# A change to a kernel

A Trainium2 kernel in raw Bass for eight cores. Each change is traced through the code before it is run; then its result is given, and at the end why.

## The inputs

The reference program's inputs, by name, type and shape, before any split over the cores:

~~~text
L0_attn_hidden_states: float32 [8, 2048, 1024]
L0_attn_ln1_g: float32 [1024]
L0_attn_ln1_b: float32 [1024]
L0_attn_ln2_g: float32 [1024]
L0_attn_ln2_b: float32 [1024]
L0_attn_q_U: float32 [1024, 16, 48]
L0_attn_q_V: float32 [16, 48, 64]
L0_attn_q_b: float32 [16, 64]
L0_attn_k_U: float32 [1024, 16, 48]
L0_attn_k_V: float32 [16, 48, 64]
L0_attn_k_b: float32 [16, 64]
L0_attn_v_U: float32 [1024, 16, 48]
L0_attn_v_V: float32 [16, 48, 64]
L0_attn_v_b: float32 [16, 64]
L0_attn_out_U: float32 [1024, 768]
L0_attn_out_V: float32 [768, 1024]
L0_attn_out_b: float32 [1024]
L0_attn_fc1_U: float32 [1024, 512]
L0_attn_fc1_V: float32 [512, 4096]
L0_attn_fc1_b: float32 [4096]
L0_attn_fc2_U: float32 [4096, 512]
L0_attn_fc2_V: float32 [512, 1024]
L0_attn_fc2_b: float32 [1024]
L0_ffn_W_r: float32 [1024, 1024]
L0_ffn_W_k: float32 [1024, 1024]
L0_ffn_W_v: float32 [1024, 1024]
L0_ffn_mu_r: float32 [1024]
L0_ffn_mu_k: float32 [1024]
~~~

## The kernel

This version passes the check below. Parts that the changes do not touch are left out, as marked.

~~~python
import numpy as np
from contextlib import ExitStack
import concourse.bass as bass
import concourse.mybir as mybir
from concourse.bass_utils import run_bass_kernel_spmd
F32 = mybir.dt.float32
BF16 = mybir.dt.bfloat16
AF = mybir.ActivationFunctionType
ALU = mybir.AluOpType
D = 1024
T = 2048
CH = 8
# ... lines 13 to 16 left out
NM = 6
# ... lines 18 to 20 left out
TB = 512
NT = 16
# ... lines 23 to 30 left out
def feat_chunks(A):
    A = np.ascontiguousarray(_f32(A))
    C, X = A.shape
    return np.ascontiguousarray(A.reshape(C // 128, 128, X).transpose(1, 0, 2).reshape(128, -1))
# ... lines 35 to 45 left out
def prep_host(inputs):
# ... lines 47 to 84 left out
    f1V = _f32(inputs["L0_attn_fc1_V"])
    g["fc1V"] = np.ascontiguousarray(
        f1V.reshape(4, 128, 4, 1024).transpose(1, 2, 0, 3).reshape(128, -1))
# ... lines 88 to 90 left out
    def add(name, arr):
        arr = _f32(arr)
        reg[name] = sum(c.shape[1] for c in cols)
        cols.append(arr)
# ... lines 95 to 108 left out
    def addb(name, arr):
        breg[name] = sum(c.shape[1] for c in bcols)
        bcols.append(_f32(arr))
# ... lines 112 to 146 left out
def build_program(host):
    nc = bass.Bass("TRN2", target_bir_lowering=False)
    es = ExitStack()
    def sem(name):
        return es.enter_context(nc.semaphore(name))
# ... lines 152 to 190 left out
    def at(name, cols, dtype, kb):
        return place(name, cols, dtype, R + int(kb * K))
    X = at("X", NT * D, F32, 0)
    f0, f3 = Ffn(), Ffn()
    wk0, wr0, wv0 = at("wk0", CH * D, BF16, 72), at("wr0", CH * D, BF16, 88), at("wv0", CH * D, BF16, 104)
    f0.zT = [at("zTa%d" % i, CH * TB, BF16, 120 + 8 * i) for i in range(2)]
    f0.XR = [at("XRa%d" % i, CH * TB, BF16, 136 + 8 * i) for i in range(2)]
    f0.XK = at("XKa", CH * TB, BF16, 152)
    f0.KA = at("KAa", CH * TB, BF16, 160)
    f0.krl = [at("krla%d" % i, 1024, BF16, 168 + 2 * i) for i in range(2)]
    f0.rt = [at("rta%d" % i, 1024, BF16, 172 + 2 * i) for i in range(2)]
    f0.tt = [at("tta%d" % i, 1024, F32, (176, 180, 192)[i]) for i in range(3)]
    zt = [at("zt%d" % i, D, BF16, 184 + 2 * i) for i in range(4)]
    x1T = [at("x1T%d" % b, CH * TB, BF16, (64, 0, 8, 16)[b]) for b in range(NB)]
    QK = [at("QK%d" % i, 2 * T, BF16, (24, 32, 128, 176)[i]) for i in range(4)]
    QS = [at("QS%d" % j, 2 * TB, BF16, 144 + 2 * j) for j in range(NB)]
    CN = [at("CN%d" % b, 6 * TB, BF16, (40, 48, 56, 160)[b]) for b in range(NB)]
    cs = [at("cs%d" % b, TB, BF16, (46, 54, 62, 166)[b]) for b in range(NB)]
    vU = at("vU", 2 * CH * VC, BF16, 72)
    qU = [at("qU%d" % i, 1024, BF16, (84.5, 184, 186)[i]) for i in range(3)]
    Wk = [at("Wk%d" % i, CH * 384, BF16, (120, 188)[i]) for i in range(2)]
    VA = [at("VA%d" % i, NT * 512, BF16, 88 + 16 * i) for i in range(2)]
    kUT = [at("kUT%d" % p, D, BF16, (126, 142, 128, 130, 126, 142, 194, 174)[p]) for p in range(NP)]
    kbB, qVP = at("kbB", NP * 128, BF16, 132), at("qVP", 2 * NM * 128, BF16, 120)
    kVT, qVTb = at("kVT", 1024, BF16, 136), at("qVTb", 1024, BF16, 138)
    Gs, vVT = at("Gs", 1024, BF16, 140), at("vVT", 1024, BF16, 194)
    AT = [at("AT%d" % i, 1024, BF16, 152 + 2 * i) for i in range(4)]
    ctt = [at("ctt%d" % i, TB, F32, 168 + 2 * i) for i in range(2)]
    cb = [at("cb%d" % i, TB, BF16, 172 + i) for i in range(2)]
    Wo = at("Wo", 6 * D, BF16, 0)
    oU = at("oU", CH * 768, BF16, 88)
    AoT = at("AoT", 6 * 768, BF16, 72)
    oB = at("oB", 6 * 128, BF16, 174)
# ... lines 224 to 243 stand in the diff
    f3.rt = [at("rtb%d" % i, 1024, BF16, 116 + 2 * i) for i in range(2)]
    f3.tt = [at("ttb%d" % i, 1024, F32, (8, 80)[i]) for i in range(2)]
    f0.x = lambda t: X[:, D * t:D * (t + 1)]
    f3.x = lambda t: S[t][:, :]
    f0.wk = lambda c, dk: wk0[:, 2048 * (dk // 2) + 256 * c + 128 * (dk % 2):][:, 0:128]
    f0.wr = lambda c: wr0[:, D * c:D * (c + 1)]
    f0.wv = lambda c: wv0[:, D * c:D * (c + 1)]
    f3.wk = lambda c, dk: wk3[dk // 4][:, 2048 * (dk // 2 % 2) + 256 * c + 128 * (dk % 2):][:, 0:128]
    f3.wr = lambda c: wr3[c // 4][:, D * (c % 4):D * (c % 4 + 1)]
    f3.wv = lambda c: wv3[c // 4][:, D * (c % 4):D * (c % 4 + 1)]
    with ExitStack() as ps:
        DB = [ps.enter_context(nc.psum_tensor("db%d" % i, [128, 2 * TB], F32)) for i in range(4)]
    with ExitStack() as ps:
        PT = [ps.enter_context(nc.psum_tensor("pt%d" % i, [128, 4 * TB], BF16)) for i in range(4)]
    with ExitStack() as ps:
        SD = ps.enter_context(nc.psum_tensor("sd", [128, 5 * TB], F32))
        CT = ps.enter_context(nc.psum_tensor("ct", [128, TB], F32))
        UB = [ps.enter_context(nc.psum_tensor("ub%d" % i, [128, TB], F32)) for i in range(2)]
    def scol(name, j=0):
        off = sreg[name] + j
        return csts[:, off:off + 1]
    nc.const_aps.register(F32, 0.0, scol("zero"))
    nc.const_aps.register(F32, 1.0, scol("one"))
    def bsl(name, j0, n):
        off = breg[name] + j0
        return bcst[:, off:off + n]
    def c3(t, n=TB):
        return t[:, :].rearrange("p (c t) -> p c t", t=n)
    def rows4(ap, b):
        return ap[TB * b:TB * (b + 1), :].rearrange("(k p) d -> p k d", p=128)
    d_const, d_bconst = sem("d_const"), sem("d_bconst")
    d_x = [sem("d_x%d" % t) for t in range(7)]
    d_wk = [sem("d_wkp%d" % p) for p in range(4)]
    d_wr, d_wv = sem("d_wr"), sem("d_wv")
    d_sp = [sem("d_sp%d" % b) for b in range(NB)]
    d_tr = [sem("d_tr%d" % i) for i in range(4)]
    d_hV = sem("d_hV")
    d_vU = [sem("d_vU%d" % i) for i in range(2)]
    d_qU = [sem("d_qU%d" % i) for i in range(3)]
    d_ku = [sem("d_ku%d" % p) for p in range(4)]
    d_sh = [sem("d_sh%d" % j) for j in range(NB)]
    d_oU, d_oV = sem("d_oU"), sem("d_oV")
    d_pk = [sem("d_pk%d" % b) for b in range(NB)]
    d_s = d_ku + d_qU + [sem("d_s%d" % t) for t in range(7, NT)]
    reloaded = [48 if t < 7 else 16 for t in range(NT)]
# ... lines 289 to 295 stand in the diff
    F0.z = sem("f0_z")
    def pe_k(pe, F, f, b, p):
        if p == 0:
            pe.wait_ge(F.xk, b + 1)
        if b:
            pe.wait_ge(F.sig if p % 2 == 0 else F.kv, 4 * (b - 1) + 3 + p // 2)
        for h in range(2):
            dk = 2 * p + h
            for c in range(CH):
                m = pe.matmul(DB[p][:, TB * h:TB * (h + 1)], f.wk(c, dk),
                              f.XK[:, TB * c:TB * (c + 1)], start=c == 0, stop=c == CH - 1)
        m.then_inc(F.k, 1)
    def pe_r(pe, F, f, b, t):
        if t == 0:
            pe.wait_ge(F.xr, b + 1)
        if t < 2:
            pe.wait_ge(F.relu, 4 * b + 1 + 2 * t)
        else:
            pe.wait_ge(F.sig, 4 * b + t - 1)
        XR = f.XR[b % 2]
        for c in range(CH):
            for h in range(2):
                m = pe.matmul(DB[2 * t % 4][:, TB * h:TB * (h + 1)],
                              XR[:, TB * c + 128 * t:TB * c + 128 * (t + 1)],
                              f.wr(c)[:, TB * h:TB * (h + 1)], start=c == 0, stop=c == CH - 1)
        m.then_inc(F.r, 1)
    def pe_v(pe, F, f, b, t):
        if t == 0:
# ... lines 324 to 378 left out
    def dve_mix_k(dve, F, f, b, kv=None):
        m0 = MIX * b
        Z, XK, XR = c3(f.zT[b % 2]), c3(f.XK), c3(f.XR[b % 2])
# ... lines 382 to 385 left out
        dve.tensor_tensor(XR[:, :, 1:TB], Z[:, :, 1:TB], Z[:, :, 0:TB - 1],
                          ALU.subtract).then_inc(F.mx, 1)
        m = dve.tensor_tensor(XR[:, :, 0:1], Z[:, :, 0:1], h0, ALU.subtract).then_inc(F.mx, 1)
# ... lines 389 to 395 left out
        for c in range(CH):
            m = dve.tensor_scalar(XK[:, c, :], XR[:, c, :], scol("muk", c), None, ALU.mult)
# ... lines 398 to 404 left out
    def dve_mix_r(dve, F, f, b, kv=None):
        m0 = MIX * b + 12
        Z, XR = c3(f.zT[b % 2]), c3(f.XR[b % 2])
        h0 = halo[b % 2][:, :].rearrange("p (c o) -> p c o", o=1)
        for c in range(CH):
            dve.tensor_scalar(XR[:, c, :], XR[:, c, :], scol("mur", c), None,
# ... lines 411 to 413 left out
        dve.tensor_tensor(XR[:, :, 1:TB], XR[:, :, 1:TB], Z[:, :, 0:TB - 1],
                          ALU.add)._wait_ge(F.mx, m0 + 8).then_inc(F.mx, 1)
        dve.tensor_tensor(XR[:, :, 0:1], XR[:, :, 0:1], h0,
                          ALU.add)._wait_ge(F.mx, m0 + 9).then_inc(F.xr, 1)
    groups = [("A", 1), ("A", 2), ("B", 0), ("A", 3), ("B", 1), ("B", 2), ("B", 3)]
# ... lines 419 to 429 left out
    def act_sd_a(act, b, k=None):
        if b == 0:
            act_sd(act, F0, mvA, sdA, k, k + 1, k + 1)
        else:
            act_sd(act, F0, mvA, sdA, 4 * b, 4 * b + 4, 4 * (group("A", b) + 2))
# ... lines 435 to 479 left out
    def act_z(act, kind, b, ks):
        g = group(kind, b)
        rs, nm, t0 = (rsA, nmA, 0) if kind == "A" else (rzB, nnB, 16)
        for k in ks:
# ... lines 484 to 488 left out
            if kind == "A":
# ... lines 490 to 494 left out
    def sp_tr(sp, kind, b):
        g = group(kind, b)
        dst = c3(f0.zT[b % 2] if kind == "A" else x1T[b])
        if kind == "A" and b >= 2:
# ... lines 499 to 512 left out
    def sp_phase0(sp):
# ... lines 514 to 516 left out
        sp_tr(sp, "A", 1)
        sp_x(sp, 2)
        sp_x(sp, 3)
        for b in range(NB - 1):
            if b + 2 < NB:
                sp_tr(sp, "A", b + 2)
# ... lines 523 to 526 left out
    def pe_phase0(pe):
# ... lines 528 to 534 left out
        for b in range(NB):
# ... lines 536 to 548 left out
            for t in range(4):
                if b == NB - 1 and t == 1:
                    pe.wait_ge(u_ev, len(early))
                pe_v(pe, F0, f0, b, t)
    def act_phase0(act):
# ... lines 554 to 558 left out
        for b in range(NB):
            for p in range(4):
                act_relu(act, F0, f0, b, p)
            if b < NB - 1:
# ... lines 563 to 565 left out
                act_z(act, "A", b + 1, range(4))
# ... lines 567 to 584 left out
    def dve_phase0(dve):
# ... lines 586 to 608 left out
        for k in range(4):
            dve.wait_ge(d_tr[k], 16 * (group("A", 1) + 1))
# ... lines 611 to 613 left out
        for b in range(1, NB - 1):
# ... lines 615 to 623 left out
            for k in range(4):
                dve.wait_ge(d_tr[k], 16 * (group("A", b + 1) + 1))
# ... lines 626 to 633 left out
            if p == 2:
                dve_stats_b(dve, b - 1, 3)
        dve_rs_b(dve, b - 1)
        for i, u in enumerate(early):
            dve_unit(dve, u)
            if i in (3, 8):
                dve_aff1(dve, i // 8)
        dve_aff1(dve, b - 1)
        for t in range(4):
            dve_kv(dve, F0, f0, b, t)
            if t == 3:
                dve_beta(dve, 0)
            if t:
                dve_stats_b(dve, b, t - 1)
        for u in prelude[:2]:
            dve_unit(dve, u)
        dve_stats_b(dve, NB - 1, 3)
        for u in prelude[2:4]:
            dve_unit(dve, u)
        dve_rs_b(dve, NB - 1)
        for u in prelude[4:]:
            dve_unit(dve, u)
    F0.hz = sem("f0_hz")
    STEPS = 20
    def step_of(p, j, n):
        return STEPS * p + j * (j + 1) + n
    early = [("G", 0), ("G", 1), ("kb",), ("Wk", 0, 0), ("Wk", 0, 1), ("cc",)] + [
# ... lines 661 to 667 stand in the diff
        return {"Q": CH, "K": CH, "V": CH, "W": 6, "ob": 6, "bo": 6, "fb": 4}.get(u[0], 1)
    def cost(u):
        return {"V": 392, "Wk": 512, "A": 512, "ob": 400, "bo": 512, "fb": 800}.get(u[0], 512) + 6.0
    def room(g, ratio):
        j = [j for j in range(NB) if g % STEPS >= j * (j + 1)][-1]
        n = g % STEPS - j * (j + 1)
        cols = 1024 if n < 2 * j else 896 if n == 2 * j else 384
        return ratio * (4 * cols + 210.0) - (2 * cols + 500.0)
    def fill(jobs, first, last, ratio):
        long, short = ([x for x in jobs if (matmuls(x[2]) == 1) == k] for k in (False, True))
        left, cur, i = 0.0, None, 0
        for g in range(first, last + 1):
            left += room(g, ratio(g))
            tail = min([x for x in short if x[0] <= g], key=lambda x: x[1], default=None)
            if tail and left < cost(tail[2]) and g < tail[1]:
                tail = None
            if tail:
                left -= cost(tail[2])
            while left > 0 or (cur and due <= g) or any(x[1] <= g for x in long):
                if cur is None:
                    ready = [x for x in long if x[0] <= g]
                    if not ready:
                        left = 0.0
                        break
                    x = min(ready, key=lambda x: x[1])
                    long.remove(x)
                    cur, due, i = x[2], x[1], 0
                n = matmuls(cur) - i
                if due > g:
                    n = min(n, max(1, round(left / cost(cur))))
                slots[g].append((cur, i, i + n))
                i += n
                left -= n * cost(cur)
                if i == matmuls(cur):
                    assert g <= due, (cur, g, due)
                    cur = None
            if tail:
                assert g <= tail[1], (tail, g)
                short.remove(tail)
                slots[g].append((tail[2], 0, 1))
        assert not long and not short and cur is None, (long, short, cur)
    def chunk_jobs(m):
        since = (0, 11, STEPS, 2 * STEPS, 3 * STEPS, 4 * STEPS)[m]
        first = (0, 1, 2, 4, 5, 6)[m]
        return [(since, step_of(first, j, 0) - 3, (kind, m, j)) for j in range(NB) for kind in "KQ"]
    fill([(0, 1, u) for u in block_units(1)], 0, 1, lambda g: 5.0)
    fill([(2, 5, u) for u in block_units(2)], 2, 5, lambda g: 2.6)
    fill([(6, 11, u) for u in block_units(3)], 6, 11, lambda g: 1.75)
    jobs = [j for m in range(1, NM) for j in chunk_jobs(m)]
    jobs += [(STEPS + 2 * (2 * p + h - 8), STEPS + 2 * (2 * p + h - 8) + 3, ("Wk", p, h))
# ... lines 718 to 727 stand in the diff
    starts = [(u, True, True) for u in early + prelude] + [
        (u, i == 0, n == matmuls(u)) for s in slots for u, i, n in s]
    on_bank, opened = [None, None], None
    for u, first, last in starts:
        if first:
            if opened is not None:
                k = 1 - unit_bank[opened]
            else:
                k = min(range(2), key=lambda k: unit_no.get(on_bank[k], -1))
            unit_bank[u], unit_prev[u] = k, on_bank[k]
            on_bank[k] = u
            if not last:
                opened = u
        if last:
            unit_no[u] = len(unit_no)
            if opened == u:
                opened = None
    NU = len(unit_no)
    u_pe, u_ev = sem("u_pe"), sem("u_ev")
    a_qk, a_exp, a_msk, a_av = sem("a_qk"), sem("a_exp"), sem("a_msk"), sem("a_av")
    c_tr, c_rc, c_mu, c_n = sem("c_tr"), sem("c_rc"), sem("c_mu"), sem("c_n")
    v_one, v_kb, v_b, v_w, v_sc = sem("v_one"), sem("v_kb"), sem("v_b"), sem("v_w"), sem("v_sc")
    f_b2, f_g2 = sem("f_b2"), sem("f_g2")
    def done(*u):
        return unit_no[u] + 1
    def merged_for(n):
        return (1, 2, 3, 5, 6, 7)[n]
    def pe_unit(pe, u, i0=0, i1=None):
# ... lines 756 to 759 left out
        if i0 == 0:
            if unit_prev[u]:
                pe.wait_ge(u_ev, done(*unit_prev[u]))
# ... lines 763 to 785 left out
        elif kind == "Wk":
            p = u[1]
            if u[2] == 0:
                pe.wait_ge(d_ku[p % 4], 16 * (p // 4 + 1))
                if p == 0:
                    pe.wait_ge(u_ev, done("G", 1))
# ... lines 792 to 795 left out
        elif kind in ("Q", "K"):
# ... lines 797 to 799 left out
            if kind == "K":
                if j == 0 and i0 == 0:
                    pe.wait_ge(u_ev, done("Wk", merged_for(n_), 1))
# ... lines 803 to 821 left out
        elif kind == "A":
            jc = u[1]
            if jc == 0 and u[2] == 0:
                pe.wait_ge(d_oU, 96)
# ... lines 826 to 831 left out
        elif kind == "ob":
# ... lines 833 to 837 left out
        elif kind == "fb":
            if i0 == 0:
                pe.wait_ge(d_f1U, 64)
# ... lines 841 to 848 left out
        elif kind == "bo":
            if u[1] == 0 and i0 == 0:
                pe.wait_ge(d_oV, 96)
                pe.wait_ge(u_ev, done("ob"))
# ... lines 853 to 865 left out
    def dve_unit(dve, u):
# ... lines 867 to 887 left out
        elif kind in ("Q", "K"):
# ... lines 889 to 893 left out
            else:
                if n == 0 and j == 0:
                    dve.wait_ge(u_ev, done("kb"))
# ... lines 897 to 907 left out
        elif kind == "A":
# ... lines 909 to 911 left out
        elif kind == "ob":
            m = dve.tensor_copy(oB[:, :].rearrange("p (j e) -> p j e", e=128),
                                bank[:, 0:6].unsqueeze(2).to_broadcast([128, 6, 128]))
        elif kind == "fb":
            m = dve.tensor_copy(pbias[:, :], bank[:, 0:4])
        elif kind == "bo":
# ... lines 918 to 923 left out
        m._wait_ge(u_pe, g + 1).then_inc(u_ev, 1)
        if kind == "fb":
# ... lines 926 to 929 left out
    def dve_beta(dve, g):
        dve.wait_ge(u_ev, done("Wk", 4 * g + 3, 1))
        v4 = vU[:, CH * VC * g:CH * VC * (g + 1)].rearrange("p (c h e) -> p c h e", h=8, e=RQ + 1)
        dve.tensor_copy(v4[:, :, :, RQ], WB[g][:, :].rearrange("p (c h) -> p c h", h=8))._wait_ge(
            d_vU[g], 64 if g else 16).then_inc(v_b, 1)
    def va4(g, j):
        return VA[g][:, 2048 * j:2048 * (j + 1)].rearrange("p (t e) -> p t e", e=32)
    def act_w(act, g, j):
        v4 = va4(g, j)[:, :, HQ]
        act.activation(v4, v4, AF.Exp, scale=0.125)._wait_ge(
            u_ev, done("V", g, 4 * j + 3)).then_inc(v_w, 1)
# ... lines 941 to 964 left out
    def pe_qk(pe, p, j, i):
# ... lines 966 to 982 left out
        m.then_inc(a_qk, 1)
    def act_exp(act, p, j, i):
# ... lines 985 to 987 left out
        if split(q):
            for s in range(2):
# ... lines 990 to 992 left out
                if s == 0:
                    m._wait_ge(a_qk, q + 1)
        else:
            b0 = TB * sd_bank(q, 0)
            act.activation(c3(AT[q % 4])[:, :, off:TB],
                           SD[:, b0:b0 + 2 * TB].rearrange("p (s t) -> p s t", t=TB)[:, :, off:TB],
                           AF.Exp, scale=0.125)._wait_ge(a_qk, q + 1).then_inc(a_exp, 1)
# ... lines 1000 to 1042 left out
    def pieces(p):
        out = []
        for q in range(4):
            r0 = 96 * p + HQ * q
            n = min(HQ, 128 - r0 % 128)
            out.append((q, 0, r0, n))
            if n < HQ:
                out.append((q, n, r0 + n, HQ - n))
# ... lines 1051 to 1059 left out
    def head_rows(n):
        out, r = [], 128 * n
        while r < 128 * (n + 1):
            k = min(RQ - r % RQ, 128 * (n + 1) - r)
            out.append((r // RQ, r % RQ, r % 128, k))
            r += k
        return out
    def moves(n):
        return sum(len(head_rows(i)) for i in range(n))
    def sp_shift(sp, n, j):
        sp.wait_ge(u_ev, max(done("Q", n, j), done("K", n, j)))
        if n == 0 and j == 0:
            for b in (1, 2):
                sp.wait_ge(d_sp[b], 16)
                sp.wait_ge(F0.z, 4 * group("B", b) + 4)
        if n == 2 and j == 0:
            sp.wait_ge(F0.add, 16)
        if n >= 3 and j == 0:
            sp.wait_ge(a_qk, 40 * (head_rows(n)[-1][0] // 2 - 3))
        for h, i, r, k in head_rows(n):
            q0 = 64 * (h % 2) + i
            sp.dma_start(
                QK[h // 2 % 4][q0:q0 + k, :].rearrange("p (a t) -> p a t", a=2)[:, :, TB * j:TB * (j + 1)],
                QS[j][r:r + k, :].rearrange("p (a t) -> p a t", a=2)).then_inc(d_sh[j], 16)
    def sp_phase1(sp):
        for g in range(STEPS * NP + NORM):
            for u, i0, i1 in slots[g] if g < STEPS * NP else []:
                if u[0] == "Q" and i1 == CH:
                    sp_shift(sp, u[1], u[2])
            for k in range(32):
# ... lines 1090 to 1096 stand in the diff
                for n in range(2 * (j + 1)):
                    yield p, j, n
    def pe_phase1(pe):
        for u in prelude:
            pe_unit(pe, u)
        before = None
        for p, j, n in steps():
            pe_qk(pe, p, j, 2 * n)
            pe_qk(pe, p, j, 2 * n + 1)
            for u, i0, i1 in slots[step_of(p, j, n)]:
                pe_unit(pe, u, i0, i1)
            if before:
                pe_av(pe, before[0], before[1], 2 * before[2])
                pe_av(pe, before[0], before[1], 2 * before[2] + 1)
            before = (p, j, n)
        pe_av(pe, before[0], before[1], 2 * before[2])
        pe_av(pe, before[0], before[1], 2 * before[2] + 1)
    v_end = {u[1:]: g for g, s in enumerate(slots) for u, i0, i1 in s if u[0] == "V" and i1 == CH}
    def weighed(g, lag):
        return [(u[0], u[1] // 4) for u, e in v_end.items() if u[1] % 4 == 3 and e + lag[u[0]] == g]
    def act_phase1(act):
        for p, j, n in steps():
            g = step_of(p, j, n)
            for v in weighed(g, (1, 99999)):
                act_w(act, *v)
            act_exp(act, p, j, 2 * n)
            act_exp(act, p, j, 2 * n + 1)
            for v in weighed(g, (99999, 1)):
                act_w(act, *v)
    def dve_ends(dve, g):
        for k in range(32):
            if last_step[k] + INV == g:
                dve_inv(dve, k)
    def dve_norms(dve, g):
        for k in range(32):
            if last_step[k] + NORM == g:
                dve_norm(dve, k)
    v_first = min(g for g, s in enumerate(slots) for u, i0, i1 in s if u[:2] == ("V", 1))
    def dve_phase1(dve):
        for p, j, n in steps():
            g = step_of(p, j, n)
            for u, i0, i1 in slots[g]:
                if i1 == matmuls(u):
                    dve_unit(dve, u)
            dve_ends(dve, g)
            for v in ([(0, 0)] if g == 0 else weighed(g, (1, 99999))):
                dve_w(dve, *v, 0)
                dve_w(dve, *v, 1)
            if g == v_first - 1:
                dve_beta(dve, 1)
            if g == 3:
                dve_aff1(dve, NB - 1)
            dve_mask(dve, p, j, 2 * n)
            dve_mask(dve, p, j, 2 * n + 1)
            for i in range(2):
# ... lines 1152 to 1159 stand in the diff
    def pool_kut(pool, p):
        pool.dma_start(kUT[p][:, :], dram["kUT"][:, D * p:D * (p + 1)]).then_inc(d_ku[p % 4], 16)
    def pool_qu(pool, n):
        if n >= 3:
            pool.wait_ge(u_pe, done("Q", n - 3, NB - 1))
        pool.dma_start(qU[n % 3][:, :], dram["qU"][:, 1024 * n:1024 * (n + 1)]).then_inc(d_qU[n % 3], 16)
    def pool_vu(pool, g, i=None):
        w0, n = CH * VC * g, CH * VC
        sl = slice(w0, w0 + n) if i is None else slice(w0 + n // 4 * i, w0 + n // 4 * (i + 1))
        pool.dma_start(vU[:, sl], dram["vU"][:, sl]).then_inc(d_vU[g], 16)
    def act_va(act, g):
        act.wait_ge(d_bconst, 16)
        v4 = VA[g][:, :].rearrange("p (t e) -> p t e", e=32)
        act.activation(v4[:, :, HQ:32],
                       bsl("vpad", 0, 32 - HQ).unsqueeze(1).to_broadcast([128, 256, 32 - HQ]),
                       AF.Identity)._wait_ge(F0.r if g == 0 else F0.v, 16).then_inc(v_one, 1)
    def pool_phase0(pool):
        pool.wait_ge(d_x[1], 16)
        for p in range(4):
            pool.dma_start(wk0[:, 2048 * p:2048 * (p + 1)],
                           dram["wkT"][:, 2048 * p:2048 * (p + 1)]).then_inc(d_wk[p], 16)
        for i in range(2):
            pool.dma_start(wr0[:, 4096 * i:4096 * (i + 1)],
                           dram["wrT"][:, 4096 * i:4096 * (i + 1)]).then_inc(d_wr, 16)
        pool.dma_start(X[:, 4 * D:8 * D].rearrange("p (k d) -> p k d", d=D),
                       rows4(x_in, 1)).then_inc(d_x[4], 16)
        for i in range(2):
# ... lines 1187 to 1189 left out
        for b in range(NB):
            for t in range(4):
                if b == 2 and t == 0:
                    pool.wait_ge(F0.r, 12)
                    for k in range(4):
                        pool.wait_ge(d_tr[k], 16 * (group("A", 3) + 1))
# ... lines 1196 to 1216 left out
    def pool_at(pool, p, i):
        pool.wait_ge(a_qk, 40 * p + i)
    def pool_f1v(pool, q, i):
        pool.dma_start(f1V[q][:, 1024 * i:1024 * (i + 1)],
                       dram["fc1V"][:, 4096 * q + 1024 * i:4096 * q + 1024 * (i + 1)]).then_inc(d_f1V[q], 16)
    def pool_phase1(pool):
# ... lines 1223 to 1227 left out
        for n in (1, 2):
            pool_at(pool, 0, 4 + 8 * (n - 1))
            pool_qu(pool, n)
        for p in range(4, 8):
            pool_at(pool, 0, 18 + 4 * (p - 4))
            pool_kut(pool, p)
        for i in range(4):
            pool_at(pool, 1, 4 + 6 * i)
            pool_vu(pool, 1, i)
        pool_at(pool, 1, 30)
        pool.dma_start(bo_bc[:, :], dram["outb_row"].partition_broadcast(128)).then_inc(d_bconst, 16)
        pool.dma_start(fb_bc[:, :], dram["fc2b_row"].partition_broadcast(128)).then_inc(d_bconst, 16)
        for n in range(3, NM):
            pool_qu(pool, n)
            if n == 4:
                pool.wait_ge(u_pe, done("Wk", 7, 1))
                pool.dma_start(vVT[:, :], dram["vVT"]).then_inc(d_hV, 16)
        pool.wait_ge(a_av, 160)
        for i in range(6):
            pool_at(pool, 4, 4 + 2 * i)
            pool.dma_start(oU[:, 1024 * i:1024 * (i + 1)],
                           dram["outU"][:, 1024 * i:1024 * (i + 1)]).then_inc(d_oU, 16)
        for jc in range(2):
            pool_at(pool, 4, 16 + 2 * jc)
            pool.dma_start(oVp[jc][:, :], dram["outV"][:, D * jc:D * (jc + 1)]).then_inc(d_oV, 16)
        for i in range(4):
            pool_at(pool, 4, 20 + 2 * i)
            pool.dma_start(f1U[:, 1024 * i:1024 * (i + 1)],
                           dram["fc1U"][:, 1024 * i:1024 * (i + 1)]).then_inc(d_f1U, 16)
        pool.wait_ge(u_pe, done("Q", NM - 1, 0))
        for jc in range(2, 6):
# ... lines 1259 to 1270 stand in the diff
    m_p2a, m_p2d, m_op, m_o, m_fb = sem("m_p2a"), sem("m_p2d"), sem("m_op"), sem("m_o"), sem("m_fb")
    first_jobs = ([("OP", t) for t in range(8)] + [("F", 0, 0), ("F", 0, 1)]
                  + [("OP", t) for t in range(8, 12)] + [("F", 1, 0), ("F", 1, 1)]
                  + [("OP", t) for t in range(12, 16)] + [("F", 2, 0), ("F", 2, 1)])
    def mlp_jobs():
        for b in range(NB):
            yield ("H", b, 0)
            yield ("H", b, 1)
            if b:
                yield ("O", b - 1, 0)
                yield ("O", b - 1, 1)
            for i in range(16):
                yield ("A", b, i)
                if i + 2 < 16:
                    if b and i in (1, 2):
                        yield ("O", b - 1, i + 1)
                    yield ("H", b, i + 2)
            if b == 0:
                yield ("F", 3, 0)
                yield ("F", 3, 1)
    job_db, job_prev, in_db = {}, {}, [None] * 4
    for n, u in enumerate(first_jobs):
        job_db[u], job_prev[u] = n % 4, in_db[n % 4]
        in_db[n % 4] = u
    n = 0
    acc_prev = in_db[2:4]
    for u in mlp_jobs():
        if u[0] != "A":
# ... lines 1299 to 1312 left out
    def pe_job(pe, u):
        if job_prev[u]:
            pe.wait_ge(*job_out(job_prev[u]))
        elif u[0] == "OP":
# ... lines 1317 to 1320 left out
            if u[1] == 3:
                pe.wait_ge(u_ev, NU)
        bank, kind = DB[job_db[u]], u[0]
        if kind == "OP":
# ... lines 1325 to 1328 left out
            if t == 0:
                pe.wait_ge(u_ev, NU)
# ... lines 1331 to 1337 left out
        elif kind == "F":
# ... lines 1339 to 1344 left out
            for h in range(2):
                pc = 2 * u[2] + h
                for c in range(CH):
                    m = pe.matmul(bank[:, TB * h:TB * (h + 1)],
                                  f1U[:, 512 * c + 128 * pc:512 * c + 128 * (pc + 1)],
                                  x2T[b % 2][:, TB * c:TB * (c + 1)], start=c == 0, stop=c == CH - 1)
            m.then_inc(m_f, 1)
        elif kind == "H":
# ... lines 1353 to 1357 left out
            for e in range(2):
                ic = 2 * i + e
                for pc in range(4):
                    m = pe.matmul(bank[:, TB * e:TB * (e + 1)],
                                  f1V[ic // 8][:, 1024 * pc + 128 * (ic % 8):1024 * pc + 128 * (ic % 8 + 1)],
                                  P1[b][:, TB * pc:TB * (pc + 1)], start=pc == 0, stop=pc == 3)
            m.then_inc(m_h, 1)
        else:
            b, t = u[1], u[2]
            if t == 0:
                pe.wait_ge(m_p2a, b + 1)
                pe.wait_ge(m_p2d, b + 1)
                if b == 0:
                    pe.wait_ge(d_f2V, 64)
            for p2 in range(4):
                for h in range(2):
                    m = pe.matmul(bank[:, TB * h:TB * (h + 1)],
                                  P2[:, TB * p2 + 128 * t:TB * p2 + 128 * (t + 1)],
                                  f2V[:, D * p2 + TB * h:D * p2 + TB * (h + 1)],
                                  start=p2 == 0, stop=p2 == 3)
            m.then_inc(m_op, 1)
    def pe_acc(pe, b, i):
        if i == 0:
            if b == 0:
                pe.wait_ge(*job_out(acc_prev[0]))
                pe.wait_ge(*job_out(acc_prev[1]))
            else:
# ... lines 1385 to 1391 stand in the diff
            for p2 in range(4):
                m = pe.matmul(DB[2 + p2 // 2][:, TB * (p2 % 2):TB * (p2 % 2 + 1)],
                              f2U[ic // 8][:, 512 * (ic % 8) + 128 * p2:512 * (ic % 8) + 128 * (p2 + 1)],
                              HM[i % 4][:, TB * e:TB * (e + 1)], start=ic == 0, stop=ic == 31)
        m.then_inc(m_a, 1)
    def pe_phase2(pe):
        for u in first_jobs:
            pe_job(pe, u)
        for u in mlp_jobs():
            if u[0] == "A":
                pe_acc(pe, u[1], u[2])
            else:
                pe_job(pe, u)
        for i in range(2):
            pe.wait_ge(d_wk[i], 32)
        for p in range(2):
            pe.wait_ge(*job_out(in_db[p]))
            pe_k(pe, F3, f3, 0, p)
        for t in range(4):
            pe_job(pe, ("O", NB - 1, t))
        for p in range(2, 4):
            pe.wait_ge(m_o, 13 + p)
            pe_k(pe, F3, f3, 0, p)
    def act_zu(act, n, wait, t, rs, nm):
        if n >= 4:
            act.wait_ge(d_tu[n % 4], 16 * (n // 4))
        elif n >= 2:
# ... lines 1419 to 1444 left out
    def act_phase2(act):
        act_op_sd(act, 0)
        for t in range(NT):
# ... lines 1448 to 1450 left out
            if t == NT - 1:
                act_p1(act, 2, [0])
            act_zu(act, t, (o_nm, t + 1), t, rsC, nmC)
            if border:
                act_p1(act, t // 4 - 1, [1] if t == NT - 1 else [0, 1])
                if t + 1 < NT:
                    act_op_sd(act, t + 1)
        for b in range(NB):
            for i in range(16):
# ... lines 1460 to 1462 left out
                if b == 3 and i in (6, 7, 8, 9):
                    act_zu(act, NT + i - 6, (F3.nm, 1), i - 6, rsD, nmD)
# ... lines 1465 to 1468 left out
    def dve_hs(dve, t):
        if t == 0:
            dve.wait_ge(u_ev, done("bo", 1))
        dve.scalar_tensor_tensor(S[t][:, :], S[t][:, :], rzB[:, t:t + 1], bo_bc[:, :], ALU.mult,
                                 ALU.add)._wait_ge(d_s[t], reloaded[t]).then_inc(o_hs, 1)
    def dve_op(dve, t):
        dve.wait_ge(o_hs, t + 1)
        dve.scalar_tensor_tensor(S[t][:, :], DB[job_db[("OP", t)]][:, :], nnB[:, t:t + 1],
                                 S[t][:, :], ALU.add, ALU.add)._wait_ge(o_pe, t + 1).then_inc(o_h, 1)
        for k in range(2):
            dve.bn_stats(st6[:, 12 * (t % 4) + 6 * k:12 * (t % 4) + 6 * k + 6],
                         S[t][:, TB * k:TB * (k + 1)])._wait_ge(o_h, t + 1).then_inc(o_bn, 1)
        dve.bn_aggr(mvC[:, 2 * t:2 * t + 2], st6[:, 12 * (t % 4):12 * (t % 4) + 12])._wait_ge(
            o_bn, 2 * t + 2).then_inc(o_ag, 1)
    def dve_op_rs(dve, t):
        dve.reciprocal(rsC[:, t:t + 1], sdC[:, t:t + 1])._wait_ge(o_sd, t + 1).then_inc(o_rs, 1)
        dve.scalar_tensor_tensor(nmC[:, t:t + 1], mvC[:, 2 * t:2 * t + 1], -1.0, rsC[:, t:t + 1],
                                 ALU.mult, ALU.mult)._wait_ge(o_rs, t + 1).then_inc(o_nm, 1)
    def dve_out(dve, b, t):
        n = 4 * b + t
        dve.wait_ge(m_fb, n + 1)
        dve.tensor_tensor(S[n][:, :], DB[job_db[("O", b, t)]][:, :], S[n][:, :],
                          ALU.add)._wait_ge(m_op, n + 1).then_inc(m_o, 1)
    def dve_stats_d(dve, b):
        for t in range(4 * b, 4 * b + 4):
            dve.wait_ge(m_o, t + 1)
            dve_bn(dve, F3, S[t][:, :], mvD[:, 2 * t:2 * t + 2], t, t % 4)
    def dve_phase2(dve):
        for t in range(NT):
            dve_op(dve, t)
            if t and t not in (8, 12):
# ... lines 1500 to 1508 stand in the diff
                    dve_out(dve, b - 1, t)
                dve_stats_d(dve, b - 1)
            if b == 3:
                dve_rs(dve, F3, mvD, sdD, rsD, nmD, 0, 12)
                for i in range(4):
                    dve.wait_ge(d_tu[i], 16 * 5)
                dve.wait_ge(m_h, 56)
                dve.memset(halo[0][:, :], 0.0).then_inc(F3.hz, 1)
                dve.wait_ge(F3.hz, 1)
                dve.wait_ge(m_a, 52)
                dve_mix_k(dve, F3, f3, 0)
                dve_mix_r(dve, F3, f3, 0)
            dve.tensor_copy(P2[:, 2 * TB:4 * TB], DB[3][:, :])._wait_ge(
                m_a, 16 * (b + 1)).then_inc(m_p2d, 1)
        for t in range(4):
            dve_out(dve, NB - 1, t)
            if t % 2 == 0:
# ... lines 1526 to 1536 stand in the diff
    def sp_zu(sp, n, dst):
        sp.wait_ge(o_z, n + 1)
        sp.dma_start_transpose(dst, zu[n % 4][:, :]).then_inc(d_tu[n % 4], 16)
    def sp_phase2(sp):
# ... lines 1541 to 1546 stand in the diff
        sp.wait_ge(m_h, 52)
        for k in range(4):
            sp_zu(sp, NT + k, c3(f3.zT[0])[:, :, 128 * k:128 * (k + 1)])
    def pool_acc(pool, b):
        for t in range(4 * b, 4 * b + 4):
            pool.wait_ge(o_z, t + 1)
            pool.dma_start(S[t][:, :], xs[128 * t:128 * (t + 1), :],
                           accum_op=ALU.add).then_inc(d_acc[b], 16)
    def pool_f2u(pool, q):
        pool.wait_ge(o_pe, 4 * q + 4)
# ... lines 1557 to 1575 stand in the diff
        for i in range(4):
            pool.dma_start(f2V[:, D * i:D * (i + 1)], dram["fc2V"][:, D * i:D * (i + 1)]).then_inc(d_f2V, 16)
        for b in range(NB):
            pool_acc(pool, b)
        for t in range(NT):
            pool.wait_ge(d_acc[t // 4], 64)
            pool.tensor_tensor(S[t][:, :], S[t][:, :], fb_bc[:, :], ALU.add).then_inc(m_fb, 1)
        pool.wait_ge(m_f, 8)
        for i in range(2):
            pool.dma_start(wk3[i][:, :], dram["wkT"][:, 4 * D * i:4 * D * (i + 1)]).then_inc(d_wk[i], 16)
        pool.wait_ge(m_h, 32)
        for i in range(2):
            pool.dma_start(wr3[i][:, :], dram["wrT"][:, 4 * D * i:4 * D * (i + 1)]).then_inc(d_wr, 16)
        pool.wait_ge(m_h, 64)
        for i in range(2):
            pool.dma_start(wv3[i][:, :], dram["wvT"][:, 4 * D * i:4 * D * (i + 1)]).then_inc(d_wv, 16)
    e_v, e_kv, e_add = sem("e_v"), sem("e_kv"), sem("e_add")
    def pe_v_last(pe):
        pe.wait_ge(F3.kv, 14)
        for h in range(2):
            for c in range(CH):
                m = pe.matmul(DB[3][:, TB * h:TB * (h + 1)],
                              f3.KA[:, TB * c + 384:TB * c + 512],
                              f3.wv(c)[:, TB * h:TB * (h + 1)], start=c == 0, stop=c == CH - 1)
            m.then_inc(e_v, 1)
    def dve_last(dve):
        for n in range(12, 15):
            tt = f3.tt[n % 2]
# ... lines 1604 to 1608 left out
            dve.scalar_tensor_tensor(tt[:, :], DB[2 * (n % 4) % 4 + 1][:, :], 0.5, f3.rt[n % 2][:, :],
# ... lines 1610 to 1614 left out
        for h in range(2):
            sl = slice(TB * h, TB * (h + 1))
            dve.scalar_tensor_tensor(f3.tt[1][:, sl], DB[3][:, sl], 0.5, f3.rt[1][:, sl], ALU.mult,
                                     ALU.mult)._wait_ge(e_v, h + 1).then_inc(e_kv, 1)
            dve.tensor_tensor(S[15][:, sl], S[15][:, sl], f3.tt[1][:, sl],
                              ALU.add)._wait_ge(e_kv, h + 1).then_inc(e_add, 1)
    def pe_phase3(pe):
        for b in range(NB):
            if b:
                for p in range(4):
                    pe_k(pe, F3, f3, b, p)
            if b == 0:
                pe.wait_ge(d_wr, 64)
            for t in range(4):
                pe_r(pe, F3, f3, b, t)
            if b == 0:
                pe.wait_ge(d_wv, 64)
            for t in range(3 if b == NB - 1 else 4):
                pe_v(pe, F3, f3, b, t)
        pe_v_last(pe)
    def act_phase3(act):
        for b in range(NB):
            act_relu(act, F3, f3, b, 0)
            act_relu(act, F3, f3, b, 1)
            if b < NB - 1:
                for k in range(4):
                    act_zu(act, NT + 4 * (b + 1) + k, (F3.nm, 2 if b == 2 else 1), 4 * (b + 1) + k, rsD, nmD)
            act_relu(act, F3, f3, b, 2)
            act_relu(act, F3, f3, b, 3)
            for t in range(4):
                act_sig(act, F3, f3, b, t)
                if b == 0 and t == 1:
                    act_sd(act, F3, mvD, sdD, 12, 16, 16)
    def dve_phase3(dve):
        for b in range(NB):
            for p in range(2 if b == 0 else 0, 4):
                dve_sq(dve, F3, f3, b, p)
            if b == 0:
                dve_stats_d(dve, NB - 1)
            if b < NB - 1:
                for i in range(4):
                    dve.wait_ge(d_tu[i], 16 * (b + 6))
                dve_mix_k(dve, F3, f3, b + 1)
                dve_mix_r(dve, F3, f3, b + 1)
            if b == 0:
                dve_rs(dve, F3, mvD, sdD, rsD, nmD, 12, 16)
            if b < NB - 1:
                for t in range(4):
                    dve_kv(dve, F3, f3, b, t)
        dve_last(dve)
    def pool_phase3(pool):
        for b in range(NB - 1):
            for t in range(4):
                pool_add(pool, F3, f3, b, t)
    def sp_phase3(sp):
        for b in range(NB):
            if b < NB - 1:
# ... lines 1672 to 1675 left out
                for k in range(4):
                    sp_zu(sp, NT + 4 * (b + 1) + k,
                          c3(f3.zT[(b + 1) % 2])[:, :, 128 * k:128 * (k + 1)])
            for t in range(4 * b, min(4 * b + 4, NT - 1)):
# ... lines 1680 to 1684 left out
        for h in range(2):
            sp.wait_ge(e_add, 4 + h)
            sp.dma_start(x_out[128 * (NT - 1):, TB * h:TB * (h + 1)],
                         S[NT - 1][:, TB * h:TB * (h + 1)]).then_inc(d_out, 16)
# ... lines 1689 to 1723 left out
def kernel(**inputs):
# ... lines 1725 to 1728 left out
    for c in range(8):
        m = {k: host[k] for k in WTENSORS}
        m["x_in"] = np.ascontiguousarray(x[c])
        in_maps.append(m)
    res = run_bass_kernel_spmd(nc, in_maps, core_ids=list(range(8)))
    return np.stack([np.asarray(res.results[c]["x_out"]) for c in range(8)], axis=0)
~~~

## The check

Each version is built for the chip and then run in the instruction-level simulator with its race detector on. The run must end, and the outputs must be finite and agree with the reference within bounds. A version can fail by a data race, a semaphore race, a deadlock, NaN or inf, wrong values, a read of memory that it has not written, or a refusal by the build. The simulator fills memory that was never written with NaN and refuses most reads of bytes that still belong to an earlier tile.

## Change 1, to the kernel above

~~~diff
--- before.py
+++ after.py
@@ -224,20 +224,20 @@
     oVp = [at("oV%d" % i, D, BF16, (100, 102, 64, 66, 68, 70)[i]) for i in range(6)]
     S = [at("S%d" % t, D, F32, kb) for t, kb in enumerate(
         (12, 16, 20, 24, 28, 32, 36, 136, 140, 144, 148, 84, 88, 92, 96, 100))]
-    x2T = [at("x2T%d" % i, CH * TB, BF16, (128, 152)[i]) for i in range(2)]
+    x2T = [at("x2T%d" % i, CH * TB, BF16, (176, 152)[i]) for i in range(2)]
     P1 = [at("P1%d" % b, 4 * TB, BF16, 104 + 4 * b) for b in range(NB)]
     f1U = at("f1U", CH * 512, BF16, 120)
-    f1V = [at("f1V%d" % q, 4 * 1024, BF16, (184, 176, 64, 72)[q]) for q in range(4)]
+    f1V = [at("f1V%d" % q, 4 * 1024, BF16, (184, 128, 64, 72)[q]) for q in range(4)]
     f2U = [at("f2U%d" % q, CH * 512, BF16, (40, 48, 56, 160)[q]) for q in range(4)]
     f2V = at("f2V", 4 * D, BF16, 0)
     HM = [at("HM%d" % i, 1024, BF16, (8, 10, 80, 82)[i]) for i in range(4)]
     P2 = at("P2", 4 * TB, BF16, 168)
     zu = [at("zu%d" % i, D, BF16, (192, 194, 172, 174)[i]) for i in range(4)]
-    wk3 = [at("wk3%d" % i, 4 * D, BF16, (128, 152)[i]) for i in range(2)]
+    wk3 = [at("wk3%d" % i, 4 * D, BF16, (176, 152)[i]) for i in range(2)]
     wr3 = [at("wr3%d" % i, 4 * D, BF16, (120, 104)[i]) for i in range(2)]
     wv3 = [at("wv3%d" % i, 4 * D, BF16, 64 + 8 * i) for i in range(2)]
     f3.zT = [at("zTb%d" % i, CH * TB, BF16, (184, 160)[i]) for i in range(2)]
-    f3.XR = [at("XRb%d" % i, CH * TB, BF16, (176, 56)[i]) for i in range(2)]
+    f3.XR = [at("XRb%d" % i, CH * TB, BF16, (128, 56)[i]) for i in range(2)]
     f3.XK = at("XKb", CH * TB, BF16, 40)
     f3.KA = at("KAb", CH * TB, BF16, 48)
     f3.krl = [at("krlb%d" % i, 1024, BF16, 112 + 2 * i) for i in range(2)]
@@ -289,7 +289,8 @@
     d_acc = [sem("d_acc%d" % b) for b in range(NB)]
     d_f1U, d_f2V = sem("d_f1U"), sem("d_f2V")
     d_f1V = [sem("d_f1V%d" % q) for q in range(4)]
-    d_f2U = [sem("d_f2U%d" % q) for q in range(4)]
+    d_f2 = [[sem("d_f2U%d" % q), (d_vU[0], d_vU[1], d_oU, d_f1U)[q]] for q in range(4)]
+    f2_base = [[0, 16], [0, 64], [0, 96], [0, 64]]
     d_tu = [sem("d_tu%d" % i) for i in range(4)]
     d_out = sem("d_out")
     F0, F3 = FfnSems(sem, "f0"), FfnSems(sem, "f3")
@@ -661,7 +662,7 @@
         ("Wk", p, h) for p in range(1, 4) for h in range(2)]
     prelude = [("K", 0, 0), ("Q", 0, 0)] + [("V", 0, t) for t in range(4)]
     slots = [[] for _ in range(STEPS * NP)]
-    RATIO = (1.4, 1.18, 1.15, 1.15, 1.1, 1.09, 1.08, 1.05)
+    RATIO = (1.4, 1.18, 1.15, 1.15, 1.1, 1.09, 1.05, 0.97)
     def block_units(j):
         return [("K", 0, j), ("Q", 0, j)] + [("V", 0, t) for t in range(4 * j, 4 * j + 4)]
     def matmuls(u):
@@ -718,10 +719,10 @@
              for p in range(4, 8) for h in range(2)]
     jobs += [(STEPS * 2, step_of(4, t // 4, 0) - 4, ("V", 1, t)) for t in range(NT)]
     merge = [("A", jc, h) for jc in range(6) for h in range(2)] + [("ob",), ("bo", 0), ("bo", 1), ("fb",)]
-    since = {"A": STEPS * 4 + 14, "ob": STEPS * 5 + 18, "bo": STEPS * 6, "fb": STEPS * 6 + 6}
+    since = {"A": STEPS * 4 + 14, "ob": STEPS * 5 + 18, "bo": STEPS * 6 + 5, "fb": STEPS * 6 + 6}
     for i, u in enumerate(merge):
-        g = since[u[0]] + (2 * i if u[0] == "A" else 5 * u[1] if u[0] == "bo" else 0)
-        jobs.append((g, g + (6 if u[0] == "A" else 12), u))
+        g = since[u[0]] + (2 * i if u[0] == "A" else 2 * u[1] if u[0] == "bo" else 0)
+        jobs.append((g, g + {"A": 6, "ob": 5, "bo": 8}.get(u[0], 12), u))
     jobs += [(STEPS * 6 + 10, STEPS * 8 - 2, ("W", hc, h)) for hc in range(6) for h in range(2)]
     fill(jobs, 11, STEPS * 8 - 2, lambda g: RATIO[g // STEPS])
     unit_no, unit_bank, unit_prev = {}, {}, {}
@@ -1090,7 +1091,7 @@
                 if last_step[k] + NORM == g:
                     sp_pack(sp, k)
     INV, NORM = 1, 2
-    HS = STEPS * 7 + 8
+    HS = {STEPS * 6 + 17 + 3 * t // 2: t for t in range(NT - 1)}
     def steps():
         for p in range(NP):
             for j in range(NB):
@@ -1152,8 +1153,8 @@
                 for v in weighed(g, (99999, 2 + i)):
                     dve_w(dve, *v, i)
             dve_norms(dve, g)
-            if HS <= g < HS + 8:
-                dve_hs(dve, g - HS)
+            if g in HS:
+                dve_hs(dve, HS[g])
         for g in range(STEPS * NP, STEPS * NP + NORM):
             dve_ends(dve, g)
             dve_norms(dve, g)
@@ -1259,12 +1260,13 @@
             pool_at(pool, 5, 2 * jc)
             pool.dma_start(oVp[jc][:, :], dram["outV"][:, D * jc:D * (jc + 1)]).then_inc(d_oV, 16)
         pool.wait_ge(u_pe, done("Q", NM - 1, NB - 1))
-        for i in range(4):
-            pool_at(pool, 6, 8 + 3 * i)
-            pool_f1v(pool, 0, i)
         for t in range(NT - 1):
-            pool_at(pool, 7, 2 + 2 * t)
+            pool_at(pool, 6, 16 + 2 * t) if t < 12 else pool_at(pool, 7, 2 * (t - 12))
             pool_reload(pool, t)
+        for q in range(2):
+            for i in range(4):
+                pool_at(pool, 7, 6 + 8 * q + 2 * i)
+                pool_f1v(pool, q, i)
     o_hs, o_pe, o_h, o_z = sem("o_hs"), sem("o_pe"), sem("o_h"), sem("o_z")
     o_bn, o_ag, o_sd, o_rs, o_nm = sem("o_bn"), sem("o_ag"), sem("o_sd"), sem("o_rs"), sem("o_nm")
     m_f, m_p1, m_h, m_g, m_a = sem("m_f"), sem("m_p1"), sem("m_h"), sem("m_g"), sem("m_a")
@@ -1385,7 +1387,8 @@
                 pe.wait_ge(m_p2a, b)
                 pe.wait_ge(m_p2d, b)
         if b == 0 and i % 4 == 0:
-            pe.wait_ge(d_f2U[i // 4], 128)
+            for k in range(2):
+                pe.wait_ge(d_f2[i // 4][k], f2_base[i // 4][k] + 64)
         pe.wait_ge(m_g, 2 * (16 * b + i + 1))
         for e in range(2):
             ic = 2 * i + e
@@ -1500,9 +1503,8 @@
                 dve_op_rs(dve, t - 1)
             if t in (7, 11, 15):
                 dve_op_rs(dve, t)
-            if t in (7, 11):
-                for i in range(1, 5):
-                    dve_hs(dve, t + i)
+            if t == 7:
+                dve_hs(dve, NT - 1)
         for b in range(NB):
             if b:
                 for t in range(4):
@@ -1526,11 +1528,11 @@
                 dve_sq(dve, F3, f3, 0, t // 2)
     F3.hz = sem("f3_hz")
     def pool_reload(pool, t):
-        if t == 0:
-            pool.wait_ge(u_ev, done("ob"))
-        if t == 9:
+        if t == 7:
             for j in range(NB):
                 pool.wait_ge(d_sh[j], 16 * moves(NM))
+        if t == 12:
+            pool.wait_ge(u_ev, max(done("ob"), done("A", 5, 1)))
         if t == NT - 1:
             pool.wait_ge(u_pe, NU)
         pool.dma_start(S[t][:, :], xs[128 * t:128 * (t + 1), :]).then_inc(d_s[t], 16)
@@ -1541,6 +1543,8 @@
         for t in range(NT):
             if t % 4 == 0 and t >= 8:
                 sp.wait_ge(m_f, 2 * (t // 4 - 2) + 2)
+            if t == 0:
+                sp.wait_ge(a_qk, 320)
             if t == 4:
                 sp.wait_ge(a_av, 320)
             sp_zu(sp, t, c3(x2T[t // 4 % 2])[:, :, 128 * (t % 4):128 * (t % 4 + 1)])
@@ -1557,19 +1561,18 @@
         for i in range(4):
             pool.wait_ge(d_tu[i], 16 * (q + 1))
         for i in range(8):
+            if q < 2 and i >= 2:
+                pool.wait_ge(d_f2[q][i % 2], f2_base[q][i % 2] + 16 * (i // 2))
             pool.dma_start(f2U[q][:, 512 * i:512 * (i + 1)],
                            dram["fc2U"][:, 4096 * q + 512 * i:4096 * q + 512 * (i + 1)]).then_inc(
-                               d_f2U[q], 16)
+                               d_f2[q][i % 2], 16)
     def pool_phase2(pool):
         pool_reload(pool, NT - 1)
-        pool.wait_ge(a_qk, 320)
         pool_f2u(pool, 0)
-        for i in range(4):
-            pool_f1v(pool, 1, i)
-        for q in (1, 2):
-            pool_f2u(pool, q)
+        pool_f2u(pool, 1)
         for i in range(4):
             pool_f1v(pool, 2, i)
+        pool_f2u(pool, 2)
         pool_f2u(pool, 3)
         for i in range(4):
             pool_f1v(pool, 3, i)
~~~

### Trace

1. Hunks in order.
   - Placement: `x2T[0]` 128→176, `f1V[1]` 176→128, `wk3[0]` 128→176, `f3.XR[0]` 176→128.
   - `d_f2U` becomes `d_f2[q]`, a pair made of `d_f2U%q` and one of `d_vU[0]`, `d_vU[1]`, `d_oU`, `d_f1U`, with `f2_base`.
   - `RATIO` is lower for p=6 and p=7. `ob` and `bo` get new start and due steps.
   - `HS` becomes a dict; DVE runs `dve_hs` 0..14 in phase 1.
   - Pool: reloads move from p=7 to p=6, and `f1V` quarters 0 and 1 load in p=7.
   - `pe_acc` waits on two semaphores.
   - `dve_phase2` keeps only `dve_hs` 15.
   - `pool_reload` waits change; `sp_phase2` gains `sp.wait_ge(a_qk, 320)`.
   - `pool_f2u` is throttled for q<2; `pool_phase2` is reordered and loses its `a_qk` 320 wait.

2. Addresses 176..184. `QK[3]` is `2 * T` bf16, 8 KiB at 176, read by pairs 3 and 7. Can the transposes into `x2T[0]` overtake pair 7? The steps give 20 per pair with two `pe_qk` each, so `a_qk` ends at 8*40 = 320. SP now waits 320 at t=0, before `sp_zu(sp, t, c3(x2T[...]))`. Per the Trainium skill, matmuls complete in program order, so every read of `QK[3]` has ended. `wk3[0]` later takes those bytes after `pool.wait_ge(m_f, 8)`, which is all eight F jobs and so the last `x2T` read. `kUT[7]`, `oB` and `zu[3]` at 174 end by 176. This region closes.

3. Addresses 128..136. `QK[2]` serves pairs 2 and 6. `f1V[1]` loads at `pool_at(pool, 7, 6 + 8 * q + 2 * i)`, so 280+14 = 294 at the earliest, while pair 6 ends at 280. No shift can still write `QK[2]`: pair 6's reads followed its shifts, and the preceding reload 7 waited for all of `d_sh`. Then `f3.XR[0]` is written by `dve_mix_k` after `dve.wait_ge(m_h, 56)`. Count 56 is 48+8, so H(3,0..7) are done; H i uses `f1V[i // 4]`, hence quarters 0 and 1 are dead. `wr3[0]` is 120..128 and does not touch it. `f1V[0]` at 184..192 overlaps `qU[1]`, `qU[2]` and `Wk[1]`; `done("Q", NM - 1, NB - 1)` and 286 counts of `a_qk` put their readers behind it, since K(5,3) has due 129.

4. Earlier reloads. Reload t<12 waits `a_qk` 256+2t, after `u_pe` reaches `done("Q", 5, 3)`. Byte by byte:
   - S0..S2 (12..24) lie on `x1T[2]` and `x1T[3]`. Their last readers are Q and K of chunk 5; at equal due `min` takes K first, so Q(5,3) is last. `Wo` is 6*1024*2 = 12 KiB, 0..12, and ends where S0 begins.
   - S3, S4 lie on `QK[0]` (pair 4 ends at 200) and S5, S6 on `QK[1]` (pair 5 ends at 240); both are below 256. Taking 768 rows as 16 heads of 48, chunk 4 covers heads 10..13 and chunk 5 heads 13..15, so chunk 5 shifts touch only pairs 6 and 7.
   - S7, S8 (136..144) lie on kernel-merge operands and `kUT` 1 and 5, whose Wk units have due steps far below 128. S9, S10 (144..152) lie on `QS`, the shift source; `if t == 7` waits `16 * moves(NM)` on every `d_sh`, before either.
   - S11 (84..88) meets the tail of `vU` (72..84.25 for VC = 392) and `qU[0]`. V(1) units are due by step 88, and Q(3) earlier.
   - S12..S14 (88..100) lie on `oU`. The wait is `max(done("ob"), done("A", 5, 1))`, on `u_ev`.
   - S15 lies on `oVp[0..1]`, and reload 15 keeps `u_pe` NU.
   The source `xs` is spilled before the reloads. The lines ordering Pool after that spill are left out, so nothing is concluded there.

5. Reload semaphores. `d_s` is four `d_ku`, three `d_qU` and nine new ones, 16 in all. Each `d_ku` had two loads and each `d_qU` two (n = 0..5 mod 3), so 32, and the reload makes 48 = `reloaded[t]`. Each earlier load was waited on by PE before its unit. No mix of partial increments can reach 48.

6. `dve_hs` in phase 1. Keys are 137 + (3t)//2: t=0 gives 137, t=7 gives 147, t=14 gives 158. All 15 are distinct and below 160. Can DVE wait for its own later instruction at t=0, `dve.wait_ge(u_ev, done("bo", 1))`? `bo` 1 starts from 127 and is due at 127+8 = 135; `fill` forces overdue jobs and asserts `g <= due`. DVE evacuates it at slot 135 or earlier, before 137. That closes the self-wait, and orders the read of `bo_bc` behind its writer too.

7. Can DVE stall on a reload that needs DVE? Reload t needs PE step about 128+t for t<12; hs t sits at 137+1.5t. Middle: reload 7 at step 135, hs 147. Reload 12 needs `a_qk` 280 (step 140), hs 12 is at 155; reload 14 step 142, hs 158. Its other waits, `d_sh` from slots up to 129 and `ob`/A up to step 123, are also earlier. No cycle.

8. Schedule. `ob` is due 123, tying with K and Q(5,2); those come first in the list, so `ob` follows. A(5,1) starts at 116 and is due 122. Could `ob` precede A(5,1) and need it? The lines of `ob` are left out; the `max` in the reload covers either order. `bo` starts at 125, after `ob`'s due 123, so its `u_ev` wait for `ob` looks backwards. Its `d_oV` 96 is loaded by `pool_at(5, 10)`, after `done("Q", 5, 0)` with due 117. W is due 158, and lower `RATIO` only delays it until the forced step.

9. `d_f2`. Bases: `d_vU[0]` one load, 16; `d_vU[1]` four, 64; `d_oU` six, 96; `d_f1U` four, 64. All agree with `f2_base`. Eight loads alternate, four per semaphore, so +64 each, as `pe_acc` waits. For q<2 at i=2 Pool waits base+16 on semaphore 0, i=3 on semaphore 1, i=7 base+48: one transfer per semaphore is in flight, so the shared-semaphore warning of the Trainium skill on DMAs is met. For q=2 and 3 several are in flight, but the only printed wait is for the full sum. Older waits (16, 64, 96, 64) are met by PE or DVE before NU, which Pool awaits in reload 15. A later F wait at 64 could only be met already.

10. `pool_phase2` order. f2U[0] (40..48) needs CN[0] free: `o_pe` 4 in `pool_f2u` covers it, so the removed 320 wait was not carrying it. The old user of that wait, f1V[1] at 176, has moved. f1V[2] at 64..72 lies on `oVp[2..5]`, freed by NU. f2u(2) waits `o_pe` 12 and transposes 8..11, which need F(0); F(0) needs no f1V or f2U. No cycle.

11. `dve_hs` 15 comes after `dve_op` 7; `dve_op` 8 needs `o_hs` 9, already at 16. `dve_op` 15 needs 16. In total 15+1 calls, in increasing t, so the `o_hs` thresholds name the right tile.

12. No fault follows from the printed lines. The riskiest access is the early reload, chiefly S9 and S12 over `QS` and `oU`; `pool.wait_ge(d_sh[j], 16 * moves(NM))` and `max(done("ob"), done("A", 5, 1))` close them. What remains uncertain is the left-out spill ordering and the `ob` body. The forecast is that the version passes.

Verdict before the run: it passes the check (chance of passing: 82 in 100).

### Result

The version passed the check.

## Why change 1 passed

A near version failed with a semaphore race:

~~~text
SemaphoreRace: Pool (I-10366) waits for semaphore $162 d_f2U0 >= 16, which can be met by Pool (I-10364) (incremented it to 16) and also by Pool (I-10365) (incremented it to 32): on hardware the wait may pass after either.
~~~

From that version to this one:

~~~diff
--- before.py
+++ after.py
@@ -290,5 +290,6 @@
     d_f1U, d_f2V = sem("d_f1U"), sem("d_f2V")
     d_f1V = [sem("d_f1V%d" % q) for q in range(4)]
-    d_f2U = [sem("d_f2U%d" % q) for q in range(4)]
+    d_f2 = [[sem("d_f2U%d" % q), (d_vU[0], d_vU[1], d_oU, d_f1U)[q]] for q in range(4)]
+    f2_base = [[0, 16], [0, 64], [0, 96], [0, 64]]
     d_tu = [sem("d_tu%d" % i) for i in range(4)]
     d_out = sem("d_out")
@@ -1387,5 +1388,6 @@
                 pe.wait_ge(m_p2d, b)
         if b == 0 and i % 4 == 0:
-            pe.wait_ge(d_f2U[i // 4], 128)
+            for k in range(2):
+                pe.wait_ge(d_f2[i // 4][k], f2_base[i // 4][k] + 64)
         pe.wait_ge(m_g, 2 * (16 * b + i + 1))
         for e in range(2):
@@ -1561,8 +1563,8 @@
         for i in range(8):
             if q < 2 and i >= 2:
-                pool.wait_ge(d_f2U[q], 16 * (i - 1))
+                pool.wait_ge(d_f2[q][i % 2], f2_base[q][i % 2] + 16 * (i // 2))
             pool.dma_start(f2U[q][:, 512 * i:512 * (i + 1)],
                            dram["fc2U"][:, 4096 * q + 512 * i:4096 * q + 512 * (i + 1)]).then_inc(
-                               d_f2U[q], 16)
+                               d_f2[q][i % 2], 16)
     def pool_phase2(pool):
         pool_reload(pool, NT - 1)
~~~

The easiest place to break was the throttle in `pool_f2u`. For q < 2 Pool must hold each piece from i=2 on until an earlier piece has landed. In the near version all eight pieces raise one semaphore, and the wait for `16 * (i - 1)` lets two be in flight. At i=2 it waits for 16 while pieces 0 and 1 are both running. The message says exactly this: `d_f2U0 >= 16` can be met by either of two Pool instructions, likely pieces 0 and 1.

This version gives even and odd pieces separate semaphores, `d_f2[q][i % 2]`, and waits for `f2_base[q][i % 2] + 16 * (i // 2)`. Before piece i, that semaphore has received pieces i-2, i-4 and so on, and the value waited for is all of them: at i=2 16 above base, at i=7 48. So no partial set can meet it. Two pieces may still be in flight, on different semaphores.

The borrowed semaphores start at 16, 64, 96 and 64, which matches their printed loads (one for group 0 by its wait, four, six, four). `pe_acc` waits for base + 64 on both, four pieces each. The rule is stated by the message; the Trainium skill's DMA page gives the same reason, one semaphore per in-flight slot.

On a chip. No chip run of this version is shown, and a pass in the simulator leaves that open.

The trace in hindsight. The forecast was right. Step 9 decided it: it counted the four bases, followed the throttle from i=2 to i=7 and found one transfer per semaphore in flight, which the result and the near version's message bear out. Step 10 says "f1V[2] at 64..72 lies on `oVp[2..5]`, freed by NU"; those four 2 KiB tiles at 64, 66, 68 and 70 do fill 64..72, and reload 15 waits `u_pe` NU, so it holds. Step 2's count of 320 and step 6's keys 137, 147 and 158 recount correctly. Three details are wrong, without changing the forecast. Step 1 says `ob` gets a new start step; `since["ob"]` stays at `STEPS * 5 + 18` and only its due step moves, from 130 to 123. Step 1 also says the reloads move to p=6; reloads 12 to 14 stay in p=7. Step 4 puts Q(3) earlier than the V(1) due step of 88; Q(3,3) is due at 92 - 3 = 89, which is still far before reload 11 at `a_qk` 278. Steps 4 and 8 leave the spill order and the body of `ob` to left-out lines; the pass settles both for the simulator only. Step 9 takes the single load of `d_vU[0]` from the wait for 16, since the call is left out.

To carry over. When DMA issue is throttled by waiting on the DMAs' own semaphore, check that each value waited for is the sum of every increment issued on it so far, save any that is ordered after the increments it counts; with two in flight, give each its own semaphore, and start reused ones from their earlier total.
